# A change to a kernel

A Trainium2 kernel in raw Bass. Each change is traced through the code before it is run; then its result is given, and at the end why.

## The inputs

From the reference program:

~~~python
kernel_name = 'mk_dlrm_tower_d1_rec_r8_f5af3c'
~~~

The reference program's inputs, by name, type and shape:

~~~text
dense_ctx: float32 [2048, 16]
ids: int32 [2048, 27]
tbl_0: float32 [1000, 128]
tbl_1: float32 [1250, 128]
tbl_2: float32 [1000, 128]
tbl_3: float32 [1000, 128]
tbl_4: float32 [1250, 128]
tbl_5: float32 [1250, 128]
tbl_6: float32 [125000, 128]
tbl_7: float32 [12500, 128]
tbl_8: float32 [1250, 128]
tbl_9: float32 [12500, 128]
tbl_10: float32 [1250, 128]
tbl_11: float32 [1250, 128]
tbl_12: float32 [1250, 128]
tbl_13: float32 [1250, 128]
tbl_14: float32 [1250, 128]
tbl_15: float32 [12500, 128]
tbl_16: float32 [1000, 128]
tbl_17: float32 [12500, 128]
tbl_18: float32 [1000, 128]
tbl_19: float32 [12500, 128]
tbl_20: float32 [1000, 128]
tbl_21: float32 [1250, 128]
tbl_22: float32 [12500, 128]
tbl_23: float32 [1000, 128]
tbl_24: float32 [1000, 128]
tbl_25: float32 [1000, 128]
tbl_26: float32 [1000, 128]
W_top1: float32 [367, 512]
b_top1: float32 [512]
W_top2: float32 [512, 256]
b_top2: float32 [256]
W_top3: float32 [256, 1]
~~~

## The kernel

This version passes the check below.

~~~python
from contextlib import ExitStack
import numpy as np
import concourse.bass as bass
from concourse import mybir
F32 = mybir.dt.float32
F32R = mybir.dt.float32r
I32 = mybir.dt.int32
ALU = mybir.AluOpType
ACT = mybir.ActivationFunctionType
P = 128
B, NF, D, CTX = 2048, 27, 128, 16
H1, H2 = 512, 256
TILES = 2
PAIRS = B // (TILES * P)
W = TILES * P
SIZES = [1000, 1250, 1000, 1000, 1250, 1250, 125000, 12500, 1250, 12500, 1250, 1250, 1250, 1250,
         1250, 12500, 1000, 12500, 1000, 12500, 1000, 1250, 12500, 1000, 1000, 1000, 1000]
MM_ROWS, CH = 1000, 8
MP = MM_ROWS // CH
NM = 8
MM_TABLES = [f for f in range(NF) if SIZES[f] == MM_ROWS][:NM]
GATHERED = [f for f in range(NF) if f not in MM_TABLES]
NG = len(GATHERED)
SLOTS = GATHERED + MM_TABLES
PARTS = 2
STAGES = 4
OH = 4
LOOK_TABLES, TR_TABLES = 2, 4
TR = [range(a, min(a + TR_TABLES, NG)) for a in range(0, NG, TR_TABLES)]
NT = len(TR)
LATE = range(NM - TR_TABLES, NM)
class Jobs:
    def __init__(self, look, look_by_dve, tr):
        self.look, self.tr, self.all = look, tr, look + TILES * tr
        self.bank = [k % 2 for k in range(look)] + TILES * [0, 2, 3, 4, 5, 1][:tr]
        self.by_dve = look_by_dve + TILES * [k % 2 for k in range(tr)]
    def after_tile(self, t):
        return range(self.look + (t + 1) * self.tr)
ACT_ONEHOTS = (5, 7)
EVERY = Jobs(NM // LOOK_TABLES, [0, 1, 0, 0], NT)
FINAL = Jobs((NM - len(LATE)) // LOOK_TABLES, [0, 1], NT + 1)
DVE_JOBS = sum(EVERY.by_dve)
ACT_JOBS = EVERY.all - DVE_JOBS
NJ = NF - 1
Q, G = 4, 32
GS = 8
STEPS = G // GS
SHIFTS, RUN = NF // 2, 9
PAIRS_CH = SHIFTS * RUN
KCH = NF // RUN
CTX_CH = [P - PAIRS_CH, CTX - (P - PAIRS_CH), 0]
K1 = [PAIRS_CH + n for n in CTX_CH]
JEXT = NF + SHIFTS
SLOT = 32
GM = (Q - 1) * SLOT + NF
MLP_JOBS = 6
BANKS = 2
N1, N2 = H1 // P, H2 // P
LAST_LAYERS = [("z", 0), ("h1", 0), ("z", 1), ("h2", 0), ("h1", 1), ("y", 0), ("h2", 1), ("y", 1)]
def first_layer_rows():
    rows = []
    for c in range(KCH):
        for s in range(1, SHIFTS + 1):
            for r in range(RUN):
                i = c * RUN + r
                a, b = sorted((SLOTS[i], SLOTS[(i + s) % NF]))
                rows.append(b * (b - 1) // 2 + a)
        rows += [NF * (NF - 1) // 2 + sum(CTX_CH[:c]) + k for k in range(CTX_CH[c])]
    return rows
def dlrm_tower(nc, ids, ids_mm, ident_in, dense_ctx, tables, W1, b1, W2, b2, W3, out):
    with ExitStack() as ctx:
        def sb(name, shape, dt):
            return ctx.enter_context(nc.sbuf_tensor(name, shape, dt))
        def ps(name, shape):
            return ctx.enter_context(nc.psum_tensor(name, shape, F32))
        def sem(name):
            return ctx.enter_context(nc.semaphore(name))
        def sb_view(tile, first, dims, start=0, count=P):
            full = tile[:]
            pitch = full.ap[0][0]
            return bass.AP(full.tensor, start * pitch + first, [[pitch, count], *dims])
        ident = sb("ident", [P, P], F32)
        row_of = sb("row_of", [P, CH], F32)
        row_of_i = sb("row_of_i", [P, CH], I32)
        w1_sb = sb("w1_sb", [P, KCH, H1], F32)
        w2_sb = sb("w2_sb", [P, N1, H2], F32)
        w3_sb = sb("w3_sb", [P, N2], F32)
        b1_sb = sb("b1_sb", [P, N1], F32)
        b2_sb = sb("b2_sb", [P, N2], F32)
        parts = sb("parts", [P, NM, PARTS, CH * D], F32R)
        idx = sb("idx", [P, TILES, NF], I32)
        rows = sb("rows", [P, TILES, NG, D], F32)
        late_rows = sb("late_rows", [P, TILES, len(LATE), D], F32)
        ids_b = sb("ids_b", [P, NM, W], I32)
        ids_f = sb("ids_f", [P, NM, W], F32)
        onehot = sb("onehot", [P, OH, CH, W], F32R)
        embT = sb("embT", [P, TILES, P, SLOT], F32)
        blocks = sb("blocks", [P, TILES, NJ, G], F32)
        turned = sb("turned", [P, TILES, JEXT * 32], F32)
        z = sb("z", [P, TILES, KCH, P], F32)
        zT = sb("zT", [P, KCH, W], F32)
        h1 = sb("h1", [P, N1, W], F32)
        h2 = sb("h2", [P, N2, W], F32)
        y = sb("y", [1, W], F32)
        stage = [turned[:, t, 0:CH * D] for t in range(TILES)] + [
            sb_view(h1, 0, [[1, CH * D]]), sb_view(blocks, 0, [[1, CH * D]])]
        emb_ps = [ps(f"emb_ps{k}", [P, 512]) for k in range(2)]
        gram_ps = [ps(f"gram_ps{k}", [P, 2, 512]) for k in range(2)]
        mlp_ps = [ps(f"mlp_ps{k}", [P, 512]) for k in range(2)]
        s_const = sem("s_const")
        s_w1 = sem("s_w1")
        s_stage = [sem(f"s_stage{k}") for k in range(STAGES)]
        s_high = sem("s_high")
        s_low = sem("s_low")
        s_rowi = sem("s_rowi")
        s_row = sem("s_row")
        s_pad = sem("s_pad")
        s_idx = [sem(f"s_idx{t}") for t in range(TILES)]
        s_idsb = sem("s_idsb")
        s_ids_a = sem("s_ids_a")
        s_conv_a = sem("s_conv_a")
        s_ctx = sem("s_ctx")
        s_rows = [[sem(f"s_rows{t}_{k}") for k in range(NT)] for t in range(TILES)]
        s_late = [sem(f"s_late{t}") for t in range(TILES)]
        pool_waited = sem("pool_waited")
        sp_waited = sem("sp_waited")
        s_ids = sem("s_ids")
        s_onehot = sem("s_onehot")
        s_away = sem("s_away")
        onehot_act = sem("onehot_act")
        emb_filled = sem("emb_filled")
        emb_act = sem("emb_act")
        emb_dve = sem("emb_dve")
        gram_filled = sem("gram_filled")
        gram_dve = sem("gram_dve")
        gram_act = sem("gram_act")
        s_turned = sem("s_turned")
        s_ext = sem("s_ext")
        s_z = sem("s_z")
        mlp_filled = sem("mlp_filled")
        mlp_moved = sem("mlp_moved")
        s_out = sem("s_out")
        def past(eng, s, value):
            if not (isinstance(value, int) and value <= 0):
                eng.wait_ge(s, value)
        def sweep(eng, body):
            body(0, True, False)
            with eng.Fori(1, PAIRS - 1) as p:
                body(p, False, False)
            body(PAIRS - 1, False, True)
        def emb_bank(jobs, job):
            bank = jobs.bank[job]
            return emb_ps[bank][:] if bank < 2 else gram_ps[bank // 2 - 1][:, bank % 2, :]
        def wait_moved(eng, p, jobs, job):
            by_dve = sum(jobs.by_dve[:job + 1])
            if jobs.by_dve[job]:
                eng.wait_ge(emb_dve, p * DVE_JOBS + by_dve)
            else:
                eng.wait_ge(emb_act, p * ACT_JOBS + job + 1 - by_dve)
        def lookup_views(k):
            return (sb_view(embT, NG + LOOK_TABLES * k, [[1, LOOK_TABLES], [SLOT, W]]),
                    emb_ps[k % 2][:].rearrange("d (f b) -> d f b", f=LOOK_TABLES))
        def row_views(jobs, t, k):
            n, slot = (len(TR[k]), TR[k][0]) if k < NT else (len(LATE), NG + LATE[0])
            return (sb_view(embT, t * P * SLOT + slot, [[1, n], [SLOT, P]]),
                    emb_bank(jobs, jobs.look + t * jobs.tr + k)[:, 0:n * P].rearrange("d (f b) -> d f b", f=n))
        def block_views(t, s, q):
            src = gram_ps[s % 2][q * 32:q * 32 + NF, :, 0:4 * Q * NJ].rearrange("i h (g c) -> i h g c", g=4)
            return (sb_view(blocks, t * NJ * G + GS * s, [[4, 2], [1, 4], [G, NJ]], q * 32, NF),
                    src[:, :, :, q * NJ:(q + 1) * NJ])
        block = ctx.enter_context(nc.Block())
        @block.sync
        def _(sp):
            def load_ids(p):
                src = ids_mm[:, bass.ts(p, W)]
                sp.dma_start(ids_b[:], src.partition_broadcast(P)).then_inc(s_idsb, 16)
            def load_first_ids(a, b, landed):
                sp.dma_start(ids_b[:, a:b, :], ids_mm[a:b, 0:W].partition_broadcast(P)).then_inc(landed, 16)
            def load_idx(p, t):
                sp.dma_start(idx[:, t, :], ids[bass.ts(p * TILES + t, P), :]).then_inc(s_idx[t], 16)
            def load_table(k):
                src = tables[MM_TABLES[k]].rearrange("(p c) d -> p (c d)", c=CH)
                sp.dma_start(stage[k % STAGES][0:MP, :], src).then_inc(s_stage[k % STAGES], 16)
            def store_y(p):
                sp.dma_start(out[bass.ts(p, W), :].rearrange("n o -> o n"), y[:]).then_inc(s_out, 16)
            sp.sem_inc(s_out, 16)
            load_idx(0, 0)
            load_idx(0, 1)
            load_first_ids(0, 2, s_ids_a)
            load_table(0)
            load_table(1)
            load_first_ids(2, NM, s_idsb)
            load_table(2)
            load_table(3)
            for k in range(STAGES, NM):
                sp.wait_ge(s_high, k - STAGES + 1)
                sp.wait_ge(s_low, k - STAGES + 1)
                load_table(k)
            sp.dma_start(ident[:], ident_in).then_inc(s_const, 16)
            for c in range(KCH):
                at = sum(K1[:c])
                sp.dma_start(w1_sb[0:K1[c], c, :], W1[at:at + K1[c], :]).then_inc(s_w1, 16)
            sp.dma_start(w2_sb[:], W2.rearrange("(k p) n -> p k n", p=P)).then_inc(s_const, 16)
            with nc.allow_non_contiguous_dma(reason="short vectors, once"):
                sp.dma_start(w3_sb[:], W3.rearrange("(k p) n -> p (k n)", p=P)).then_inc(s_const, 16)
                sp.dma_start(b1_sb[:], b1.rearrange("(k p) -> p k", p=P)).then_inc(s_const, 16)
                sp.dma_start(b2_sb[:], b2.rearrange("(k p) -> p k", p=P)).then_inc(s_const, 16)
            def body(p, first, last):
                if not last:
                    sp.wait_ge(s_ids, p + 1)
                    load_ids(p + 1)
                if first:
                    sp.wait_ge(s_pad, 1)
                past(sp, mlp_filled, (p - 1) * MLP_JOBS + TILES)
                src = dense_ctx[bass.ts(p, W), :].rearrange("(t p) c -> p t c", p=P)
                for c in range(KCH):
                    if CTX_CH[c]:
                        at = sum(CTX_CH[:c])
                        sp.dma_start(z[:, :, c, PAIRS_CH:PAIRS_CH + CTX_CH[c]], src[:, :, at:at + CTX_CH[c]]
                                     ).then_inc(s_ctx, 16)
                if not last:
                    for t in range(TILES):
                        for k in range(NT):
                            sp.wait_ge(s_rows[t][k], (p + 1) * 16 * len(TR[k]))
                            sp.sem_inc(sp_waited, 1)
                        load_idx(p + 1, t)
                if not first:
                    sp.wait_ge(mlp_moved, BANKS + p * MLP_JOBS)
                    store_y(p - 1)
            sweep(sp, body)
            sp.wait_ge(mlp_moved, BANKS + (PAIRS - 1) * MLP_JOBS + len(LAST_LAYERS))
            store_y(PAIRS - 1)
            sp.wait_ge(s_out, (PAIRS + 1) * 16)
        @block.gpsimd
        def _(pool):
            pool.iota(row_of_i[:], [[1, CH]], base=0, channel_multiplier=CH).then_inc(s_rowi, 1)
            def body(p, first, last):
                for t in range(TILES):
                    pool.wait_ge(s_idx[t], (p + 1) * 16)
                    for k in range(NT):
                        past(pool, emb_filled, (p - 1) * EVERY.all + EVERY.look + t * NT + k + 1)
                        pool.sem_inc(pool_waited, 1)
                        for n in TR[k]:
                            f = GATHERED[n]
                            pool.indirect_dma_start(rows[:, t, n, :], None, tables[f],
                                                    bass.IndirectOffsetOnAxis(idx[:, t, f:f + 1], 0)
                                                    ).then_inc(s_rows[t][k], 16)
                    if last:
                        for n, f in enumerate(LATE):
                            g = MM_TABLES[f]
                            pool.indirect_dma_start(late_rows[:, t, n, :], None, tables[g],
                                                    bass.IndirectOffsetOnAxis(idx[:, t, g:g + 1], 0)
                                                    ).then_inc(s_late[t], 16)
            sweep(pool, body)
        @block.scalar
        def _(act):
            def split_high(k):
                act.wait_ge(s_stage[k % STAGES], 16 * (k // STAGES + 1))
                nc.scalar.activation(parts[0:MP, k, 0, :], stage[k % STAGES][0:MP, :], ACT.Copy).then_inc(s_high, 1)
            def make_onehot(f):
                act.wait_ge(s_row, 1)
                act.wait_ge(s_ids, 1)
                act.wait_ge(emb_filled, (f - OH) // LOOK_TABLES + 1)
                for c in range(CH):
                    nc.scalar.activation(onehot[:, f % OH, c, :], ids_f[:, f, :], ACT.Abs,
                                         bias=row_of[:, c:c + 1], scale=-1.0).then_inc(s_away, 1)
                act.wait_ge(s_away, CH * (ACT_ONEHOTS.index(f) + 1))
                nc.scalar.activation(onehot[:, f % OH], onehot[:, f % OH].bitcast(F32), ACT.Relu,
                                     bias=1.0, scale=-1.0).then_inc(onehot_act, 1)
            def move_lookup(p, k):
                act.wait_ge(emb_filled, p * EVERY.all + k + 1)
                nc.scalar.activation(*lookup_views(k), ACT.Copy).then_inc(emb_act, 1)
            def move_rows(p, jobs, t, k):
                act.wait_ge(emb_filled, p * EVERY.all + jobs.look + t * jobs.tr + k + 1)
                nc.scalar.activation(*row_views(jobs, t, k), ACT.Copy).then_inc(emb_act, 1)
            def move_z(p, t):
                act.wait_ge(mlp_filled, p * MLP_JOBS + t + 1)
                nc.scalar.activation(zT[:, :, t * P:(t + 1) * P],
                                     mlp_ps[t][:, 0:KCH * P].rearrange("k (c b) -> k c b", c=KCH),
                                     ACT.Copy).then_inc(mlp_moved, 1)
            def bias_relu(dst, bias, p, job, ns):
                act.wait_ge(mlp_filled, p * MLP_JOBS + job + 1)
                for m, n in enumerate(ns):
                    last = nc.scalar.activation(dst[:, n, :], mlp_ps[job % 2][:, m * W:(m + 1) * W], ACT.Relu,
                                                bias=bias[:, n:n + 1])
                last.then_inc(mlp_moved, 1)
            def move_y(p):
                act.wait_ge(mlp_filled, (p + 1) * MLP_JOBS)
                act.wait_ge(s_out, (p + 1) * 16)
                nc.scalar.activation(y[:], mlp_ps[1][0:1, 0:W], ACT.Copy).then_inc(mlp_moved, 1)
            def keep_blocks(p, t, s):
                step = t * STEPS + s
                act.wait_ge(gram_filled, p * TILES * STEPS + step + 1)
                past(act, s_turned, (p - 1) * TILES + t + 1)
                for q in range(Q):
                    last = nc.scalar.activation(*block_views(t, s, q), ACT.Copy)
                last.then_inc(gram_act, 1)
            def last_layers(kind, t):
                job = LAST_LAYERS.index((kind, t))
                act.wait_ge(mlp_filled, (PAIRS - 1) * MLP_JOBS + job + 1)
                src, cols = mlp_ps[job % 2], bass.ts(t, P)
                if kind == "z":
                    done = nc.scalar.activation(zT[:, :, cols], src[:, 0:KCH * P].rearrange("k (c b) -> k c b", c=KCH),
                                                ACT.Copy)
                elif kind == "y":
                    if t == 0:
                        act.wait_ge(s_out, PAIRS * 16)
                    done = nc.scalar.activation(y[:, cols], src[0:1, 0:P], ACT.Copy)
                else:
                    dst, bias, count = (h1, b1_sb, N1) if kind == "h1" else (h2, b2_sb, N2)
                    for n in range(count):
                        done = nc.scalar.activation(dst[:, n, cols], src[:, bass.ts(n, P)], ACT.Relu,
                                                    bias=bias[:, n:n + 1])
                done.then_inc(mlp_moved, 1)
            def layers(p, step):
                if step == 0:
                    move_z(p, 1)
                elif step == 1:
                    act.wait_ge(s_const, 16 * 5)
                    bias_relu(h1, b1_sb, p, 2, (0, 1))
                    bias_relu(h1, b1_sb, p, 3, (2, 3))
                elif step == 2:
                    bias_relu(h2, b2_sb, p, 4, (0, 1))
                else:
                    move_y(p)
            act.sem_inc(mlp_moved, BANKS)
            for k in range(NM):
                if k == ACT_ONEHOTS[0]:
                    make_onehot(k)
                    move_lookup(0, 0)
                split_high(k)
            make_onehot(ACT_ONEHOTS[1])
            def body(p, first, last):
                jobs = FINAL if last else EVERY
                for k in range(EVERY.look):
                    if k < jobs.look and not jobs.by_dve[k] and not (first and k == 0):
                        move_lookup(p, k)
                    if not first and k < 2:
                        layers(p - 1, k)
                for t in range(TILES):
                    for k in range(jobs.tr):
                        if not jobs.by_dve[jobs.look + t * jobs.tr + k]:
                            move_rows(p, jobs, t, k)
                    if not first:
                        layers(p - 1, 2 + t)
                    for s in range(1, STEPS, 2):
                        if last and t and s == STEPS - 1:
                            last_layers("z", 0)
                        keep_blocks(p, t, s)
                if not last:
                    move_z(p, 0)
            sweep(act, body)
            for kind, t in LAST_LAYERS[1:]:
                last_layers(kind, t)
        @block.vector
        def _(dve):
            def split_low(k):
                dve.wait_ge(s_stage[k % STAGES], 16 * (k // STAGES + 1))
                dve.wait_ge(s_high, k + 1)
                nc.vector.tensor_tensor(parts[0:MP, k, 1, :], stage[k % STAGES][0:MP, :],
                                        parts[0:MP, k, 0, :].bitcast(F32), ALU.subtract).then_inc(s_low, 1)
            def convert_ids(p):
                dve.wait_ge(s_idsb, (p + 1) * 16)
                past(dve, s_onehot, p * NM - len(ACT_ONEHOTS))
                if isinstance(p, int) and p == 1:
                    dve.wait_ge(onehot_act, len(ACT_ONEHOTS))
                nc.vector.tensor_copy(ids_f[:], ids_b[:]).then_inc(s_ids, 1)
                dve.wait_ge(s_ids, p + 1)
            def make_onehot(p, k):
                if k >= OH:
                    dve.wait_ge(emb_filled, p * EVERY.all + (k - OH) // LOOK_TABLES + 1)
                else:
                    past(dve, emb_filled, (p - 1) * EVERY.all + (k + NM - OH) // LOOK_TABLES + 1)
                for c in range(CH):
                    last = nc.vector.tensor_scalar(onehot[:, k % OH, c, :], ids_f[:, k, :], row_of[:, c:c + 1], None,
                                                   ALU.is_equal)
                last.then_inc(s_onehot, 1)
            def move_lookup(p, k):
                dve.wait_ge(emb_filled, p * EVERY.all + k + 1)
                nc.vector.tensor_copy(*lookup_views(k)).then_inc(emb_dve, 1)
            def move_rows(p, jobs, t, k):
                dve.wait_ge(emb_filled, p * EVERY.all + jobs.look + t * jobs.tr + k + 1)
                nc.vector.tensor_copy(*row_views(jobs, t, k)).then_inc(emb_dve, 1)
            def keep_blocks(p, t, s):
                step = t * STEPS + s
                dve.wait_ge(gram_filled, p * TILES * STEPS + step + 1)
                for q in range(Q):
                    last = nc.vector.tensor_copy(*block_views(t, s, q))
                last.then_inc(gram_dve, 1)
            def turn(p, t):
                dve.wait_ge(gram_dve, (p * TILES + t + 1) * (STEPS // 2))
                dve.wait_ge(gram_act, (p * TILES + t + 1) * (STEPS // 2))
                past(dve, s_z, (p - 1) * TILES + t + 1)
                nc.vector.transpose(turned[:, t, 0:NJ * G], blocks[:, t, :, :].rearrange("p j g -> p (j g)")
                                    ).then_inc(s_turned, 1)
                dve.wait_ge(s_turned, p * TILES + t + 1)
                nc.vector.tensor_copy(turned[:, t, NF * 32:], turned[:, t, 0:SHIFTS * 32]).then_inc(s_ext, 1)
                base = t * JEXT * 32
                nc.vector.tensor_copy(sb_view(turned, base + NJ * 32 + NJ - SHIFTS, [[1, SHIFTS]]),
                                      sb_view(turned, base + (NJ - SHIFTS) * 32 + NJ, [[32, SHIFTS]])
                                      ).then_inc(s_ext, 1)
                dve.wait_ge(s_ext, (p * TILES + t + 1) * 2)
                past(dve, mlp_filled, (p - 1) * MLP_JOBS + t + 1)
                src = sb_view(turned, t * JEXT * 32 + 32, [[33 * RUN, KCH], [32, SHIFTS], [33, RUN]])
                dst = z[:, t, :, 0:PAIRS_CH].rearrange("b c (s r) -> b c s r", r=RUN)
                nc.vector.tensor_copy(dst, src).then_inc(s_z, 1)
            dve.memset(z[:, :, 1:, PAIRS_CH:], 0.0).then_inc(s_pad, 1)
            dve.wait_ge(s_rowi, 1)
            nc.vector.tensor_copy(row_of[:], row_of_i[:]).then_inc(s_row, 1)
            dve.memset(embT[:, :, :, NF:], 0.0).then_inc(s_pad, 1)
            dve.wait_ge(s_ids_a, 16)
            nc.vector.tensor_copy(ids_f[:, 0:2, :], ids_b[:, 0:2, :]).then_inc(s_conv_a, 1)
            dve.wait_ge(s_row, 1)
            dve.wait_ge(s_conv_a, 1)
            make_onehot(0, 0)
            split_low(0)
            make_onehot(0, 1)
            split_low(1)
            dve.wait_ge(s_idsb, 16)
            nc.vector.tensor_copy(ids_f[:, 2:, :], ids_b[:, 2:, :]).then_inc(s_ids, 1)
            dve.wait_ge(s_ids, 1)
            for k in range(2, NM):
                if k >= OH:
                    split_low(k)
                if k not in ACT_ONEHOTS:
                    make_onehot(0, k)
                if k < OH:
                    split_low(k)
                if k == LOOK_TABLES * 2:
                    move_lookup(0, 1)
            dve.wait_ge(s_low, NM)
            dve.memset(blocks[:], 0.0).then_inc(s_pad, 1)
            def body(p, first, last):
                jobs = FINAL if last else EVERY
                for k in range(EVERY.look):
                    if k < jobs.look and jobs.by_dve[k] and not first:
                        move_lookup(p, k)
                    if last:
                        continue
                    if not first and (k + 1) * LOOK_TABLES <= NM - OH:
                        for f in range(k * LOOK_TABLES, (k + 1) * LOOK_TABLES):
                            make_onehot(p, OH + f)
                    if k == 1:
                        convert_ids(p + 1)
                    if k == 2 and not first:
                        make_onehot(p + 1, 0)
                        make_onehot(p + 1, 1)
                for t in range(TILES):
                    for k in range(jobs.tr):
                        if jobs.by_dve[jobs.look + t * jobs.tr + k]:
                            move_rows(p, jobs, t, k)
                    if t:
                        turn(p, 0)
                    for s in range(0, STEPS, 2):
                        keep_blocks(p, t, s)
                        if first:
                            make_onehot(p + 1, (t * STEPS + s) // 2)
                        elif not last and s == 0:
                            make_onehot(p + 1, 2 + t)
                turn(p, 1)
            sweep(dve, body)
        @block.tensor
        def _(pe):
            def bank_free(p, jobs, job):
                bank = jobs.bank[job]
                if bank >= 2:
                    t = (job - jobs.look) // jobs.tr
                    past(pe, (gram_dve, gram_act)[bank // 2 - 1], (p * TILES + t) * (STEPS // 2))
                    return
                before = [j for j in range(job) if jobs.bank[j] == bank]
                if before:
                    wait_moved(pe, p, jobs, before[-1])
                elif not (isinstance(p, int) and p == 0):
                    wait_moved(pe, p - 1, EVERY, max(j for j in range(EVERY.all) if EVERY.bank[j] == bank))
            def lookup(p, k):
                bank_free(p, EVERY, k)
                for m in range(LOOK_TABLES):
                    f = k * LOOK_TABLES + m
                    if isinstance(p, int) and p == 0:
                        pe.wait_ge(s_high, f + 1)
                        if f in ACT_ONEHOTS:
                            pe.wait_ge(onehot_act, ACT_ONEHOTS.index(f) + 1)
                        else:
                            pe.wait_ge(s_onehot, sum(k not in ACT_ONEHOTS for k in range(f + 1)))
                    else:
                        pe.wait_ge(s_onehot, p * NM - len(ACT_ONEHOTS) + f + 1)
                    for part in range(PARTS):
                        if part and isinstance(p, int) and p == 0:
                            pe.wait_ge(s_low, f + 1)
                        for c in range(CH):
                            last = nc.tensor.matmul(emb_ps[k % 2][:, m * W:(m + 1) * W],
                                                    parts[0:MP, f, part, c * D:(c + 1) * D],
                                                    onehot[0:MP, f % OH, c, :],
                                                    start=(c == 0 and part == 0),
                                                    stop=(c == CH - 1 and part == PARTS - 1))
                last.then_inc(emb_filled, 1)
            def transpose_rows(p, jobs, t, k):
                job = jobs.look + t * jobs.tr + k
                bank_free(p, jobs, job)
                if k < NT:
                    pe.wait_ge(s_rows[t][k], (p + 1) * 16 * len(TR[k]))
                    gathered = [rows[:, t, n, :] for n in TR[k]]
                else:
                    pe.wait_ge(s_late[t], 16 * len(LATE))
                    gathered = [late_rows[:, t, n, :] for n in range(len(LATE))]
                for m, table_rows in enumerate(gathered):
                    done = nc.tensor.transpose(emb_bank(jobs, job)[:, m * P:(m + 1) * P], table_rows, ident[:])
                done.then_inc(emb_filled, 1)
            def gram(p, t, s):
                step = t * STEPS + s
                past(pe, (gram_dve, gram_act)[s % 2], p * (TILES * STEPS // 2) + step // 2)
                for g in range(GS):
                    four = embT[:, t, (GS * s + g) * Q:(GS * s + g + 1) * Q, :]
                    last = nc.tensor.matmul(gram_ps[s % 2][0:GM, g // 4, (g % 4) * Q * NJ:(g % 4 + 1) * Q * NJ],
                                            four.rearrange("d q f -> d (q f)")[:, 0:GM], four[:, :, 0:NJ],
                                            start=True, stop=True)
                last.then_inc(gram_filled, 1)
            def transpose_z(p, t):
                pe.wait_ge(s_z, p * TILES + t + 1)
                pe.wait_ge(s_ctx, (p + 1) * 16 * sum(n > 0 for n in CTX_CH))
                pe.wait_ge(mlp_moved, p * MLP_JOBS + t + 1)
                for c in range(KCH):
                    last = nc.tensor.transpose(mlp_ps[t][:, c * P:(c + 1) * P], z[:, t, c, :], ident[:])
                last.then_inc(mlp_filled, 1)
            def layers(p, step):
                base = p * MLP_JOBS
                if step == 0:
                    transpose_z(p, 1)
                elif step == 1:
                    pe.wait_ge(s_w1, 16 * KCH)
                    pe.wait_ge(s_const, 16 * 5)
                    for job in (2, 3):
                        pe.wait_ge(mlp_moved, BANKS + base + 2)
                        for m in range(2):
                            n = 2 * (job - 2) + m
                            for c in range(KCH):
                                last = nc.tensor.matmul(mlp_ps[job % 2][:, m * W:(m + 1) * W],
                                                        w1_sb[0:K1[c], c, n * P:(n + 1) * P], zT[0:K1[c], c, :],
                                                        start=(c == 0), stop=(c == KCH - 1))
                        last.then_inc(mlp_filled, 1)
                elif step == 2:
                    pe.wait_ge(mlp_moved, BANKS + base + 4)
                    for m in range(N2):
                        for n in range(N1):
                            last = nc.tensor.matmul(mlp_ps[0][:, m * W:(m + 1) * W],
                                                    w2_sb[:, n, m * P:(m + 1) * P], h1[:, n, :],
                                                    start=(n == 0), stop=(n == N1 - 1))
                    last.then_inc(mlp_filled, 1)
                else:
                    pe.wait_ge(mlp_moved, BANKS + base + 5)
                    for m in range(N2):
                        last = nc.tensor.matmul(mlp_ps[1][0:1, 0:W], w3_sb[:, m:m + 1], h2[:, m, :],
                                                start=(m == 0), stop=(m == N2 - 1))
                    last.then_inc(mlp_filled, 1)
            def last_layers(kind, t):
                job, cols = LAST_LAYERS.index((kind, t)), bass.ts(t, P)
                dst = mlp_ps[job % 2]
                source = {"h1": "z", "h2": "h1", "y": "h2"}.get(kind)
                before = max(job - BANKS, LAST_LAYERS.index((source, t)) if source else job - BANKS)
                pe.wait_ge(mlp_moved, BANKS + (PAIRS - 1) * MLP_JOBS + before + 1)
                if kind == "z":
                    pe.wait_ge(s_z, (PAIRS - 1) * TILES + t + 1)
                    if t == 0:
                        pe.wait_ge(s_ctx, PAIRS * 16 * sum(n > 0 for n in CTX_CH))
                    for c in range(KCH):
                        done = nc.tensor.transpose(dst[:, c * P:(c + 1) * P], z[:, t, c, :], ident[:])
                elif kind == "h1":
                    for n in range(N1):
                        for c in range(KCH):
                            done = nc.tensor.matmul(dst[:, bass.ts(n, P)], w1_sb[0:K1[c], c, n * P:(n + 1) * P],
                                                    zT[0:K1[c], c, cols], start=(c == 0), stop=(c == KCH - 1))
                elif kind == "h2":
                    for m in range(N2):
                        for n in range(N1):
                            done = nc.tensor.matmul(dst[:, bass.ts(m, P)], w2_sb[:, n, m * P:(m + 1) * P],
                                                    h1[:, n, cols], start=(n == 0), stop=(n == N1 - 1))
                else:
                    for m in range(N2):
                        done = nc.tensor.matmul(dst[0:1, 0:P], w3_sb[:, m:m + 1], h2[:, m, cols],
                                                start=(m == 0), stop=(m == N2 - 1))
                done.then_inc(mlp_filled, 1)
            def body(p, first, last):
                jobs = FINAL if last else EVERY
                for k in range(EVERY.look):
                    if k < jobs.look:
                        lookup(p, k)
                    if not first and k < 2:
                        layers(p - 1, k)
                if first:
                    pe.wait_ge(s_const, 16 * 5)
                    pe.wait_ge(s_pad, 3)
                for t in range(TILES):
                    for k in range(jobs.tr):
                        transpose_rows(p, jobs, t, k)
                    if not first:
                        layers(p - 1, 2 + t)
                    wait_moved(pe, p, jobs, max(j for j in jobs.after_tile(t) if jobs.by_dve[j]))
                    wait_moved(pe, p, jobs, max(j for j in jobs.after_tile(t) if not jobs.by_dve[j]))
                    for s in range(STEPS):
                        if last and t and s == STEPS - 1:
                            last_layers("z", 0)
                        gram(p, t, s)
                if not last:
                    transpose_z(p, 0)
            sweep(pe, body)
            for kind, t in LAST_LAYERS[1:]:
                last_layers(kind, t)
def kernel(**inputs):
    import concourse.bacc as bacc
    from concourse.bass_utils import run_bass_kernel_spmd
    nc = bacc.Bacc("TRN2", target_bir_lowering=False, num_devices=1)
    arrays = {}
    def give(name, a):
        a = np.ascontiguousarray(a)
        arrays[name] = a
        return nc.dram_tensor(name, a.shape, mybir.dt.from_np(a.dtype), kind="ExternalInput").ap()
    ids_in = np.asarray(inputs["ids"]).reshape(B // P, Q, G, NF).transpose(0, 2, 1, 3).reshape(B, NF)
    ids = give("in_ids", ids_in)
    ids_mm = give("in_ids_mm", ids_in[:, MM_TABLES].T)
    ident = give("in_ident", np.eye(P, dtype=np.float32))
    dense_ctx = give("in_dense_ctx", inputs["dense_ctx"])
    tables = [give(f"in_tbl_{f}", inputs[f"tbl_{f}"]) for f in range(NF)]
    W1 = give("in_W_top1", np.asarray(inputs["W_top1"])[first_layer_rows()])
    b1, W2, b2, W3 = (give(f"in_{n}", inputs[n]) for n in ("b_top1", "W_top2", "b_top2", "W_top3"))
    out = nc.dram_tensor("out", (B, 1), F32, kind="ExternalOutput").ap()
    dlrm_tower(nc, ids, ids_mm, ident, dense_ctx, tables, W1, b1, W2, b2, W3, out)
    r = run_bass_kernel_spmd(nc, [arrays], core_ids=[0])
    return r.results[0]["out"]
~~~

## The check

Each version is built for the chip and then run in the instruction-level simulator with its race detector on. The run must end, and the outputs must be finite and agree with the reference within bounds. A version can fail by a data race, a semaphore race, a deadlock, NaN or inf, wrong values, a read of memory that it has not written, or a refusal by the build. The simulator fills memory that was never written with NaN and refuses most reads of bytes that still belong to an earlier tile.

## Change 1, to the kernel above

~~~diff
--- before.py
+++ after.py
@@ -139,6 +139,7 @@
         s_z = sem("s_z")
         mlp_filled = sem("mlp_filled")
         mlp_moved = sem("mlp_moved")
+        relu_dve = sem("relu_dve")
         s_out = sem("s_out")
         def past(eng, s, value):
             if not (isinstance(value, int) and value <= 0):
@@ -308,7 +309,7 @@
                     done = nc.scalar.activation(y[:, cols], src[0:1, 0:P], ACT.Copy)
                 else:
                     dst, bias, count = (h1, b1_sb, N1) if kind == "h1" else (h2, b2_sb, N2)
-                    for n in range(count):
+                    for n in range(count // 2 if t else count):
                         done = nc.scalar.activation(dst[:, n, cols], src[:, bass.ts(n, P)], ACT.Relu,
                                                     bias=bias[:, n:n + 1])
                 done.then_inc(mlp_moved, 1)
@@ -459,6 +460,14 @@
                             make_onehot(p + 1, 2 + t)
                 turn(p, 1)
             sweep(dve, body)
+            cols = bass.ts(TILES - 1, P)
+            for kind, dst, bias, count in (("h1", h1, b1_sb, N1), ("h2", h2, b2_sb, N2)):
+                job = LAST_LAYERS.index((kind, TILES - 1))
+                dve.wait_ge(mlp_filled, (PAIRS - 1) * MLP_JOBS + job + 1)
+                for n in range(count // 2, count):
+                    done = nc.vector.tensor_scalar(dst[:, n, cols], mlp_ps[job % 2][:, bass.ts(n, P)],
+                                                   bias[:, n:n + 1], 0.0, ALU.add, ALU.max)
+                done.then_inc(relu_dve, 1)
         @block.tensor
         def _(pe):
             def bank_free(p, jobs, job):
@@ -558,6 +567,8 @@
                 source = {"h1": "z", "h2": "h1", "y": "h2"}.get(kind)
                 before = max(job - BANKS, LAST_LAYERS.index((source, t)) if source else job - BANKS)
                 pe.wait_ge(mlp_moved, BANKS + (PAIRS - 1) * MLP_JOBS + before + 1)
+                if t and kind in ("h2", "y"):
+                    pe.wait_ge(relu_dve, 1 if kind == "h2" else 2)
                 if kind == "z":
                     pe.wait_ge(s_z, (PAIRS - 1) * TILES + t + 1)
                     if t == 0:
@@ -591,8 +602,10 @@
                     pe.wait_ge(s_pad, 3)
                 for t in range(TILES):
                     for k in range(jobs.tr):
+                        if last and t and k == NT:
+                            layers(p - 1, 3)
                         transpose_rows(p, jobs, t, k)
-                    if not first:
+                    if not first and not (last and t):
                         layers(p - 1, 2 + t)
                     wait_moved(pe, p, jobs, max(j for j in jobs.after_tile(t) if jobs.by_dve[j]))
                     wait_moved(pe, p, jobs, max(j for j in jobs.after_tile(t) if not jobs.by_dve[j]))
~~~

### Trace

1. The diff, hunk by hunk.
- Hunk 1: a new semaphore `relu_dve`.
- Hunk 2: ScalarE `last_layers` does only `count // 2` bias-relu chunks when `t` is 1; reads `mlp_ps[job % 2]`, writes `h1`, `h2`, increments `mlp_moved`.
- Hunk 3: after its sweep VectorE does the upper chunks of ("h1", 1) and ("h2", 1) with `tensor_scalar`; waits `mlp_filled`, reads `mlp_ps[job % 2]`, writes `h1`, `h2`, increments `relu_dve`.
- Hunk 4: TensorE waits `relu_dve` 1 before ("h2", 1) and 2 before ("y", 1).
- Hunk 5: in the last pair, tile 1, `layers(p - 1, 3)` moves to before `transpose_rows(p, jobs, 1, NT)`.

2. Numbers. PAIRS = 2048 // 256 = 8, so `(PAIRS - 1) * MLP_JOBS` = 42. N1 = 4, N2 = 2. The jobs of `LAST_LAYERS` are z0 = 0, h1,0 = 1, z1 = 2, h2,0 = 3, h1,1 = 4, y0 = 5, h2,1 = 6, y1 = 7. Job j uses `mlp_ps[j % 2]` and raises `mlp_filled` to 43 + j. Jobs 4 and 6 both land in `mlp_ps[0]`, shape [128, 512] fp32, 2048 bytes per partition: exactly one bank.

3. Hunk 2, the ScalarE loop. Job 4: `range(4 // 2)` gives n = 0, 1, columns 0 to 255 of `mlp_ps[0]`, into `h1[:, 0:2, 128:256]`. Job 6: `range(1)` gives n = 0, columns 0 to 127, into `h2[:, 0, 128:256]`. `done` is defined in both, so `mlp_moved` still rises once per job. Jobs 1 and 3 have `t` = 0 and keep the full count.

4. Hunk 3, coverage and legality. For h1, `range(2, 4)` reads columns 256 to 511 into `h1[:, 2:4, 128:256]`; for h2, `range(1, 2)` reads columns 128 to 255 into `h2[:, 1, 128:256]`. With step 3 every chunk has one writer. The operation is max(x + bias, 0), the Relu with bias. The Trainium skill, "PSUM — Partial Sum Buffer", gives VectorE read access to PSUM and allows one tensor input from there; here there is one, the bias is an SBUF pointer scalar and the output is fp32 SBUF. Are the biases loaded before VectorE reads them? TensorE passed `pe.wait_ge(s_const, 16 * 5)` in pair 0, long before it raises `mlp_filled` to 47, which VectorE waits on.

5. Hunk 3, the waits. VectorE waits `mlp_filled` ≥ 42 + 4 + 1 = 47, the increment on the last matmul of job 4, then ≥ 49 for job 6. Are old readers of `h1[:, 2:4, 128:256]` finished? The last is `layers(6, 2)` on TensorE; ScalarE waited for it on `mlp_filled` before moving that job, and job 4 waits `mlp_moved` ≥ 2 + 42 + 2 + 1 = 47, which is later. The same chain covers `h2` against `layers(6, 3)`. Job 3 reads only `h1[:, n, 0:128]`, disjoint bytes. The neighbour before, the last copy in `turn(7, 1)`, writes `z`, which these instructions do not touch.

6. Hunk 4. Job 6 reads `h1[:, 0:4, 128:256]` and overwrites `mlp_ps[0]`. `before` = max(4, 4) = 4, so it waits `mlp_moved` ≥ 49, ScalarE's job 4, and `relu_dve` ≥ 1, VectorE's half. Job 7 has `before` = max(5, 6) = 6, waits `mlp_moved` ≥ 51 and `relu_dve` ≥ 2, covering both halves of `h2`. `relu_dve` has one incrementing engine, and the second increment needs `mlp_filled` 49, which needs the first; each value has one meaning. No cycle forms: job 4 needs job 2, which needs `s_z` ≥ 16 from `turn(7, 1)`, issued before the new VectorE loop.

7. Do ScalarE and VectorE meet in one bank? ScalarE has `act.wait_ge(mlp_filled, (PAIRS - 1) * MLP_JOBS + job + 1)`, 47 for job 4. VectorE has `dve.wait_ge(mlp_filled, (PAIRS - 1) * MLP_JOBS + job + 1)`, also 47. ScalarE then reads `src[:, bass.ts(n, P)]` for n = 0, 1 and VectorE reads `mlp_ps[job % 2][:, bass.ts(n, P)]` for n = 2, 3, both on all 128 partitions, so all four quadrants. ScalarE has no wait on `relu_dve`, VectorE none on `mlp_moved`. Only TensorE waits on both, afterwards. One increment releases both engines: VectorE has been idle since `turn(7, 1)`, and ScalarE has at most job 3 to finish. The Trainium skill, "PSUM — Partial Sum Buffer", states that two different engines on one bank and quadrant at once raise a collision error, a ScalarE read against a VectorE read included, even at disjoint columns, and that colliding readers mostly get wrong data. Nothing orders these two read streams, so this is a PSUM bank conflict in `mlp_ps[0]`. Job 6 repeats it at `mlp_filled` 49, columns 0 to 127 against 128 to 255.

8. Hunk 5, order on TensorE. NG = 19, so NT = 5 and `FINAL.tr` = 6; k = 5 exists only in the last pair. `layers(6, 3)` now runs between k = 4 and k = 5 of tile 1, once, since `not (last and t)` removes the old call. It waits `mlp_moved` ≥ 2 + 36 + 5 = 43, ScalarE's `layers(6, 2)`, issued in tile 0, so it is reachable. The order of `mlp_filled` increments is unchanged: 42 still precedes job 0's 43.

9. Hunk 5, a cycle? `FINAL.by_dve` for a tile is [0, 1, 0, 1, 0, 1], so ScalarE moves k = 0, 2, 4 and then runs `move_y(6)`, waiting `mlp_filled` ≥ 42; k = 5 belongs to VectorE. TensorE's k = 5 uses bank 1 and waits `emb_dve` for tile 0's k = 5, then `s_late[1]` ≥ 64, as before. `move_y(6)` also waits `s_out` ≥ 112, which is `store_y(5)`, independent of the move. The y matmul writes `mlp_ps[1]`, whose last reader is ScalarE's job 3 of pair 6 at `mlp_moved` 42, below the 43 waited for. The transpose after it writes `emb_ps[1]`, a different tensor. This hunk leaves the ordering intact.

10. The end. The final `sp.wait_ge(mlp_moved, BANKS + (PAIRS - 1) * MLP_JOBS + len(LAST_LAYERS))` is 52, and ScalarE still makes eight increments after 44.

11. Weighing. Counts, coverage, operands and the reordering close. The one fault is step 7: ScalarE and VectorE read the single bank `mlp_ps[0]` with no semaphore between them, first at job 4 and again at job 6. The lack of ordering holds on every schedule. How the simulator treats two reads of disjoint columns is not stated in the printed lines, which leaves room for a pass, but by the hardware rule it is a collision. The forecast is a data race in the form of a PSUM bank conflict at ("h1", 1) of the last pair.

Verdict before the run: it fails with a data race (chance of passing: 22 in 100).

### Result

The version failed with a data race.

~~~text
PsumBankConflict: PSUM bank conflict (core 0): Activation READ(mlp_ps0) and the earlier DVE READ(mlp_ps0) both use PSUM bank 6, partitions 0-31, and nothing orders them: the earlier instruction is DVE instruction #721 and engine Activation is only synchronized with DVE instructions through #719.
Prior Instruction I-1373 : DVE TensorScalarPtr out=[dt.float32@h1_set+896:[[1024, 128], [1, 128]]] in=[dt.float32@mlp_ps0_set+384:[[512, 128], [1, 128]], dt.float32@b1_sb_set+3:[[4, 128], [1, 1]], 0] op0=AluOpType.add reverse0=False op1=AluOpType.max reverse1=False apply_transpose=False is_tensor_scalar_addr=False is_scalar_tensor_tensor=False is_tensor_tensor_scan=False negate_second_output=False  update:S[relu_dve]++1
Current Instruction I-937 : ACT Activation wait:S[mlp_filled]>=47 out=[dt.float32@h1_set+128:[[1024, 128], [1, 128]]] in=[dt.float32@mlp_ps0_set:[[512, 128], [1, 128]], dt.float32@b1_sb_set:[[4, 128], [1, 1]], 1, 0] func=ActivationFunctionType.Relu 
~~~

## Trying a fix

Step 7 found this: I-937 (ScalarE, columns 0 to 127) and I-1373 (VectorE, columns 384 to 511) read `mlp_ps[0]`, bank 6, in job 4, released by the same `mlp_filled` 47. Giving VectorE's chunks `emb_ps[0]`, idle by then, keeps the engines parallel; job 6 too.

~~~diff
--- before.py
+++ after.py
@@ -466,5 +466,5 @@
                 dve.wait_ge(mlp_filled, (PAIRS - 1) * MLP_JOBS + job + 1)
                 for n in range(count // 2, count):
-                    done = nc.vector.tensor_scalar(dst[:, n, cols], mlp_ps[job % 2][:, bass.ts(n, P)],
+                    done = nc.vector.tensor_scalar(dst[:, n, cols], emb_ps[0][:, bass.ts(n, P)],
                                                    bias[:, n:n + 1], 0.0, ALU.add, ALU.max)
                 done.then_inc(relu_dve, 1)
@@ -579,10 +579,12 @@
                     for n in range(N1):
                         for c in range(KCH):
-                            done = nc.tensor.matmul(dst[:, bass.ts(n, P)], w1_sb[0:K1[c], c, n * P:(n + 1) * P],
+                            done = nc.tensor.matmul((emb_ps[0] if t and n >= N1 // 2 else dst)[:, bass.ts(n, P)],
+                                                    w1_sb[0:K1[c], c, n * P:(n + 1) * P],
                                                     zT[0:K1[c], c, cols], start=(c == 0), stop=(c == KCH - 1))
                 elif kind == "h2":
                     for m in range(N2):
                         for n in range(N1):
-                            done = nc.tensor.matmul(dst[:, bass.ts(m, P)], w2_sb[:, n, m * P:(m + 1) * P],
+                            done = nc.tensor.matmul((emb_ps[0] if t and m >= N2 // 2 else dst)[:, bass.ts(m, P)],
+                                                    w2_sb[:, n, m * P:(m + 1) * P],
                                                     h1[:, n, cols], start=(n == 0), stop=(n == N1 - 1))
                 else:
~~~

ScalarE and VectorE now read different banks. The new risk is reuse of `emb_ps[0]`: its last reader is ScalarE's move of k = 0 in tile 1, covered by TensorE's `wait_moved` before the last grams. Job 6 overwrites VectorE's job 4 input only after `relu_dve` 1. No PSUM is added, column offsets stay, and counts are unchanged, so a pass is likely. Chance of passing: 92 in 100.

The patched version passed the check.

The run confirms that the reads in job 4 no longer conflict and that no second fault shows in the check; the patched version was not run on a chip. The patch cures the fault: ScalarE and VectorE read separate banks, without an added wait, and the split of the work stays. It gives up nothing of the change. One sentence written before the run is wrong: job 6 does not overwrite VectorE's job 4 input, since it writes columns 128 to 255 of `emb_ps[0]` and VectorE read columns 256 to 511 there. The wait for `relu_dve` 1 keeps TensorE's write out of the bank until that read is done. The moved `layers(p - 1, 3)` passed only together with the rest, so no run tests it alone.

## Why change 1 failed

The rule is that two engines may not use one PSUM bank and quadrant unordered, reads against reads included. The Trainium skill, "PSUM — Partial Sum Buffer", states it and the message applies it.

Before the change ScalarE was the only reader of `mlp_ps`, and TensorE was held off by `mlp_moved`.

A chip would be harmed where the reads overlap: that page reports a collision error and mostly wrong data, even at disjoint columns.

The trace in hindsight. Step 7 decided it, with the right cause, and it holds. The doubt of step 11, how the simulator treats two reads of disjoint columns, is settled by the message: it reports a bank conflict between columns from 384 and columns from 0. The repeat at job 6, `mlp_filled` 49, was not reached by the failing run, since the message stops at job 4; the patched version does not have it, as VectorE reads `emb_ps[0]` there too.

To carry over. When a change splits the evacuation of one PSUM tile between ScalarE and VectorE, check whether both parts lie in the same 2 KiB bank and quadrant. If so, they need separate banks or quadrants, or an order between the two readers, such as a semaphore gives; disjoint columns and a shared wait on the producer are not enough.
